# A change to a kernel

A Trainium2 kernel in raw Bass. Each change is traced through the code before it is run; then its result is given, and at the end why.

## The inputs

From the reference program:

~~~python
kernel_name = 'mk_rec_standalone_d1_rec_r8_31b990'
~~~

The reference program's inputs, by name, type and shape:

~~~text
r_numerical: float32 [512, 13]
r_cat_features: int32 [26, 512]
L0_rec_tables: float32 [26, 6250, 128]
L0_rec_w_wide: float32 [13, 1]
L0_rec_b_wide: float32 [1]
L0_rec_W1: float32 [3341, 256]
L0_rec_b1: float32 [256]
L0_rec_W2: float32 [256, 128]
L0_rec_b2: float32 [128]
L0_rec_W3: float32 [128, 1]
L0_rec_b3: float32 [1]
~~~

## The kernel

This version passes the check below.

~~~python
from contextlib import ExitStack
import concourse.bass as bass
from concourse import mybir
F32 = mybir.dt.float32
I32 = mybir.dt.int32
U8 = mybir.dt.uint8
ALU = mybir.AluOpType
ACT = mybir.ActivationFunctionType
P = 128
LATE_TABLES = (23, 24)
LATE = len(LATE_TABLES)
SLOTS = 4
BY_SYNC = [(0, 2), (0, 3)]
BY_SCALAR = [(0, 1)]
REGS = 32
ROWS_A_STEP = 4
PICK_TABLE = 12
PICK_FROM = 2
PICK_RING = 6
PICK_PIECE = 4
W1_CUTS = [0, 2, 8, 17, 26]
def build(nc, num, cat, tables, w_wide, b_wide, W1, b1, W2, b2, W3, b3, out):
    B, NUM = num.shape
    T, V, D = tables.shape
    H1, H2 = W2.shape
    CH = B // P
    KH = H1 // P
    K0 = NUM + 1
    BODY = T - LATE
    TILES = LATE * CH
    ROW = D * 4
    PER = V // P
    REST = V - PER * P
    BLOCKS = PER + 1
    PW = (CH - PICK_FROM) * P
    PC = PICK_FROM * P
    PIECES = PER // PICK_PIECE + 1
    assert 0 < REST <= P and PER % PICK_PIECE == 0
    assert LATE == 2 and B == CH * P and D == P and H2 == P and KH == 2 and T * CH <= P and W1_CUTS[-1] == T
    assert all(t == 0 for t, c in BY_SYNC + BY_SCALAR)
    OTHERS = [t for t in range(2, T) if t not in LATE_TABLES]
    HALVES = {t: [(t, lo, lo + CH // 2) for lo in range(0, CH, CH // 2)] for t in OTHERS}
    HALVES[PICK_TABLE].remove((PICK_TABLE, PICK_FROM, CH))
    PARTS = [(1, 0, CH)] + [part for t in OTHERS[:-4] for part in HALVES[t]] + [(0, 0, CH - 1)]
    PARTS += [part for t in OTHERS[-4:-2] for part in HALVES[t]] + [(0, CH - 1, CH)]
    PARTS += [part for t in OTHERS[-2:] for part in HALVES[t]]
    LAST = len(PARTS)
    assert sum(hi - lo for t, lo, hi in PARTS) == BODY * CH - (CH - PICK_FROM) and PARTS[0][1:] == (0, CH)
    PICK_PARTS = (4, LAST - 16)
    PICK_END = LAST - 15
    def blocks(i):
        lo, hi = PICK_PARTS
        return range((i - lo) * BLOCKS // (hi - lo), (i + 1 - lo) * BLOCKS // (hi - lo)) if lo <= i < hi else range(0)
    def rows_apart(t, c):
        return (t, c) in BY_SYNC + BY_SCALAR
    BODY_TILES = [(0, 0)] + [(t, c) for t, lo, hi in PARTS for c in range(lo, hi) if (t, c) != (0, 0) and not rows_apart(t, c)]
    def part_of(t, c):
        return next(i for i, (u, lo, hi) in enumerate(PARTS) if u == t and lo <= c < hi)
    def by_pool(i):
        t, lo, hi = PARTS[i]
        return sum(not rows_apart(t, c) for c in range(lo, hi))
    rows = tables.rearrange("t v d -> (t v) d")
    row_bytes = tables.bitcast(U8).rearrange("t v d -> t (v d)")
    ctx = ExitStack()
    with ctx:
        def sb(name, shape, dt=F32):
            return ctx.enter_context(nc.sbuf_tensor(name, shape, dt))
        def bank(name):
            return ctx.enter_context(nc.psum_tensor(name, [P, 512], F32))
        def sem(name):
            return ctx.enter_context(nc.semaphore(name))
        def chunk(c):
            return slice(c * P, (c + 1) * P)
        def late_turn(n):
            return turn[(LAST + n) % 2][:, 0:P]
        def total_of(c):
            return total[c % 2][:, 0:D]
        first_cat = sb("first_cat", [P, 1], I32)
        first_lim = sb("first_lim", [P, 1])
        first_neg = sb("first_neg", [P, 1])
        first_row = sb("first_row", [P, 1], I32)
        cat_sb = sb("cat_sb", [T * CH, P], I32)
        cat_lim = sb("cat_lim", [T * CH, P])
        cat_neg = sb("cat_neg", [T * CH, P])
        cat_row = sb("cat_row", [T * CH, P])
        cat_byte = sb("cat_byte", [T * CH, P], I32)
        base = sb("base", [P, T, CH], I32)
        row_idx = sb("row_idx", [P, T * CH], I32)
        ident = sb("ident", [P, P])
        w1 = sb("w1", [P, T, H1])
        w1_num = sb("w1_num", [NUM, H1])
        vec_rows = sb("vec_rows", [KH + 2, P])
        vec_cols = sb("vec_cols", [P, KH + 2])
        b1_col, b2_col, w3_col = vec_cols[:, 0:KH], vec_cols[:, KH:KH + 1], vec_cols[:, KH + 1:KH + 2]
        ones = sb("ones", [P, D])
        w3_wide = sb("w3_wide", [P, D])
        w_wide_sb = sb("w_wide_sb", [K0, 1])
        w2 = sb("w2", [P, KH, H2])
        b3_sb = sb("b3_sb", [P, 1])
        table_warm = sb("table_warm", [1, 1])
        num_sb = sb("num_sb", [P, CH, K0])
        num_t = sb("num_t", [K0, B])
        wide = sb("wide", [P, CH])
        emb = sb("emb", [P, T, CH, D])
        emb_t = sb("emb_t", [P, SLOTS, B])
        emb_sum = sb("emb_sum", [P, B])
        late_t = sb("late_t", [P, TILES, P])
        h1 = sb("h1", [P, KH, B])
        h2 = sb("h2", [H2, B])
        late_sum = sb("late_sum", [P, CH, D])
        y = sb("y", [P, CH, D])
        block_rows = sb("block_rows", [P, BLOCKS, D])
        pick_cat = sb("pick_cat", [P, PW], I32)
        pick_lim = sb("pick_lim", [P, PW])
        pick_neg = sb("pick_neg", [P, PW])
        pick_row = sb("pick_row", [P, PW])
        row_int = sb("row_int", [P, BLOCKS], I32)
        row_no = sb("row_no", [P, BLOCKS])
        hot = sb("hot", [P, PICK_RING, PW])
        pick_t = sb("pick_t", [P, PW])
        first_layer = [bank(f"first_layer{k}") for k in range(KH)]
        turn = [bank(f"turn{i}") for i in range(2)]
        mlp = [bank(f"mlp{i}") for i in range(2)]
        total = [bank(f"total{i}") for i in range(2)]
        idx_bank, num_bank = mlp
        pick_bank = total[0]
        wide_cols, vec_place = mlp[0][:, 0:CH], mlp[1][:, 0:KH + 2]
        first_loaded = sem("first_loaded")
        cat_loaded = sem("cat_loaded")
        num_loaded = sem("num_loaded")
        w1_num_loaded = sem("w1_num_loaded")
        small_loaded = sem("small_loaded")
        w1_loaded = [sem(f"w1_loaded{i}") for i in range(len(W1_CUTS) - 1)]
        ident_steps = sem("ident_steps")
        base_ready = sem("base_ready")
        ones_ready = sem("ones_ready")
        vecs_ready = sem("vecs_ready")
        w3_ready = sem("w3_ready")
        first_steps = sem("first_steps")
        cat_steps = sem("cat_steps")
        index_turned = sem("index_turned")
        rows_ready = sem("rows_ready")
        bytes_ready = sem("bytes_ready")
        fetched = {tile: sem(f"fetched{tile[0]}_{tile[1]}") for tile in BY_SYNC + BY_SCALAR}
        pick_cat_loaded = sem("pick_cat_loaded")
        blocks_loaded = [sem(f"blocks_loaded{i}") for i in range(PIECES)]
        row_int_ready = sem("row_int_ready")
        row_no_ready = sem("row_no_ready")
        pick_steps = sem("pick_steps")
        hot_ready = sem("hot_ready")
        hot_used = sem("hot_used")
        pick_copied = sem("pick_copied")
        pick_added = sem("pick_added")
        num_turned = sem("num_turned")
        num_copied = sem("num_copied")
        wide_done = sem("wide_done")
        vecs_turned = sem("vecs_turned")
        wide_ready = sem("wide_ready")
        gathered = [sem(f"gathered{t}_{lo}") for t, lo, hi in PARTS]
        turned = sem("turned")
        copied = sem("copied")
        added = sem("added")
        used = sem("used")
        late_gathered = [sem(f"late_gathered{n}") for n in range(TILES)]
        late_turned = sem("late_turned")
        late_copied = sem("late_copied")
        late_summed = sem("late_summed")
        h1_low_done = sem("h1_low_done")
        h1_high_done = sem("h1_high_done")
        h1_low_ready = sem("h1_low_ready")
        h1_high_ready = sem("h1_high_ready")
        h2_done = sem("h2_done")
        h2_ready = sem("h2_ready")
        final_done = sem("final_done")
        y_ready = sem("y_ready")
        stored = sem("stored")
        SMALL = 7
        def load_piece(eng, i):
            lo, hi = i * PICK_PIECE, (i + 1) * PICK_PIECE
            if hi <= PER:
                eng.dma_start(block_rows[:, lo:hi, :],
                              tables[PICK_TABLE, 0:PER * P, :].rearrange("(p j) d -> p j d", j=PER)[:, lo:hi, :]
                              ).then_inc(blocks_loaded[i], 16)
            else:
                eng.dma_start(block_rows[0:REST, PER, :], tables[PICK_TABLE, PER * P:V, :]).then_inc(blocks_loaded[i], 16)
        def load_places(eng, t, c, lo):
            regs = [eng.alloc_register(f"at{c}_{lo + i}") for i in range(REGS)]
            eng.load(regs, cat_byte[t * CH + c:t * CH + c + 1, lo:lo + REGS])
            return regs
        def fetch_row(eng, reg, t, c, b):
            at = eng.snap(reg, donate=True, min_val=0, max_val=(V - 1) * ROW)
            eng.dma_start(emb[b:b + 1, t, c, :].bitcast(U8), row_bytes[t:t + 1, bass.ds(at, ROW)]
                          ).then_inc(fetched[t, c], 16)
        block = ctx.enter_context(nc.Block())
        @block.sync
        def _(sp):
            with nc.allow_non_contiguous_dma(reason="one index for each partition"):
                sp.dma_start(first_cat[:, :], cat[0:1, 0:P].rearrange("a p -> p a")).then_inc(first_loaded, 16)
            for i, loaded in enumerate(w1_loaded):
                lo, hi = W1_CUTS[i], W1_CUTS[i + 1]
                sp.dma_start(w1[:, lo:hi, :], W1[NUM + lo * D:NUM + hi * D, :].rearrange("(t d) n -> d t n", d=D)
                             ).then_inc(loaded, 16)
            sp.wait_ge(bytes_ready, 1)
            for t, c in BY_SYNC:
                for lo in range(0, P, REGS):
                    regs = load_places(sp, t, c, lo)
                    for i in range(REGS):
                        fetch_row(sp, regs[i], t, c, lo + i)
                    del regs
            for c in range(CH):
                sp.wait_ge(y_ready, c + 1)
                sp.dma_start(out[chunk(c), :], y[:, c, :]).then_inc(stored, 16)
            sp.wait_ge(stored, 16 * CH)
        @block.gpsimd
        def _(gp):
            nc.gpsimd.memset(ident[:, :], 0.0).then_inc(ident_steps, 1)
            gp.wait_ge(ident_steps, 1)
            nc.gpsimd.affine_select(out=ident[:, :], in_=ident[:, :], compare_op=ALU.not_equal, fill=1.0,
                                    base=0, pattern=[[-1, P]], channel_multiplier=1).then_inc(ident_steps, 1)
            nc.gpsimd.iota(base[:, :, :], pattern=[[V, T], [0, CH]], base=0,
                           channel_multiplier=0).then_inc(base_ready, 1)
            nc.gpsimd.iota(row_int[:, 0:PER], pattern=[[1, PER]], base=0, channel_multiplier=PER
                           ).then_inc(row_int_ready, 1)
            nc.gpsimd.iota(row_int[:, PER:BLOCKS], pattern=[[1, 1]], base=PER * P, channel_multiplier=1
                           ).then_inc(row_int_ready, 1)
            def gather(t, c, index, landed):
                nc.gpsimd.indirect_dma_start(emb[:, t, c, :], None, rows, bass.IndirectOffsetOnAxis(ap=index, axis=0)
                                             ).then_inc(landed, 16)
            def column(t, c):
                return row_idx[:, t * CH + c:t * CH + c + 1]
            gp.wait_ge(first_steps, 3)
            gather(0, 0, first_row[:, :], gathered[part_of(0, 0)])
            gp.wait_ge(rows_ready, 1)
            for t, c in BODY_TILES[1:]:
                gather(t, c, column(t, c), gathered[part_of(t, c)])
            for n in range(TILES):
                c, g = divmod(n, LATE)
                gather(LATE_TABLES[g], c, column(LATE_TABLES[g], c), late_gathered[n])
        @block.tensor
        def _(pe):
            pe.wait_ge(ident_steps, 2)
            pe.wait_ge(cat_steps, 3)
            nc.tensor.transpose(idx_bank[:, 0:T * CH], cat_row[:, :],
                                ident[0:T * CH, 0:T * CH]).then_inc(index_turned, 1)
            pe.wait_ge(num_loaded, 16)
            pe.wait_ge(ones_ready, 1)
            for c in range(CH):
                mm = nc.tensor.transpose(num_bank[0:K0, chunk(c)], num_sb[:, c, :], ident[:, :])
            mm.then_inc(num_turned, 1)
            pe.wait_ge(num_copied, 1)
            pe.wait_ge(w1_num_loaded, 16)
            for k in range(KH):
                nc.tensor.matmul(first_layer[k][:, :], w1_num[:, chunk(k)], num_t[0:NUM, :], start=True, stop=True)
            pe.wait_ge(small_loaded, 16 * SMALL)
            for c in range(CH):
                mm = nc.tensor.matmul(wide_cols[:, c:c + 1], num_t[:, chunk(c)], w_wide_sb[:, :],
                                      start=True, stop=True)
            mm.then_inc(wide_done, 1)
            nc.tensor.transpose(vec_place, vec_rows[:, :],
                                ident[0:KH + 2, 0:KH + 2]).then_inc(vecs_turned, 1)
            def turn_part(i):
                t, lo, hi = PARTS[i]
                if by_pool(i):
                    pe.wait_ge(gathered[i], 16 * by_pool(i))
                if i >= 2:
                    pe.wait_ge(added, i - 1)
                for c in range(lo, hi):
                    if (t, c) in fetched:
                        pe.wait_ge(fetched[t, c], 16 * P)
                    mm = nc.tensor.transpose(turn[i % 2][:, chunk(c)], emb[:, t, c, :], ident[:, :])
                mm.then_inc(turned, 1)
            def wait_w1(t, seen=set()):
                part = max(i for i, lo in enumerate(W1_CUTS) if lo <= t)
                if part not in seen:
                    pe.wait_ge(w1_loaded[part], 16)
                    seen.add(part)
            def sum_part(i):
                t, lo, hi = PARTS[i]
                cols = slice(lo * P, hi * P)
                wait_w1(t)
                pe.wait_ge(copied, i + 1)
                for k in range(KH):
                    mm = nc.tensor.matmul(first_layer[k][:, cols], w1[:, t, chunk(k)], emb_t[:, i % SLOTS, cols],
                                          start=False, stop=False, skip_group_check=True)
                mm.then_inc(used, 1)
            def pick_block(j):
                if j % PICK_PIECE == 0:
                    pe.wait_ge(blocks_loaded[j // PICK_PIECE], 16)
                pe.wait_ge(hot_ready, j + 1)
                n = P if j < PER else REST
                mm = nc.tensor.matmul(pick_bank[:, 0:PW], block_rows[0:n, j, :], hot[0:n, j % PICK_RING, :],
                                      start=(j == 0), stop=(j == PER))
                mm.then_inc(hot_used, 1)
            def sum_picked():
                pe.wait_ge(pick_copied, 1)
                for k in range(KH):
                    nc.tensor.matmul(first_layer[k][:, PC:B], w1[:, PICK_TABLE, chunk(k)], pick_t[:, :],
                                     start=False, stop=False, skip_group_check=True)
            for i in range(LAST):
                turn_part(i)
                for j in blocks(i):
                    pick_block(j)
                sum_part(i)
                if i == PICK_END:
                    sum_picked()
            def turn_tile(n):
                c, g = divmod(n, LATE)
                pe.wait_ge(late_gathered[n], 16)
                if n < 2:
                    pe.wait_ge(added, LAST - 1 + n)
                else:
                    pe.wait_ge(late_copied, n - 1)
                nc.tensor.transpose(late_turn(n), emb[:, LATE_TABLES[g], c, :], ident[:, :]
                                    ).then_inc(late_turned, 1)
            def sum_tile(n):
                c, g = divmod(n, LATE)
                pe.wait_ge(late_copied, n + 1)
                for k, (done, ready) in enumerate([(h1_low_done, h1_low_ready), (h1_high_done, h1_high_ready)]):
                    if c >= 1 and g == 0:
                        pe.wait_ge(ready, c)
                    mm = nc.tensor.matmul(first_layer[k][:, chunk(c)], w1[:, LATE_TABLES[g], chunk(k)], late_t[:, n, :],
                                          start=False, stop=False, skip_group_check=True)
                    if g == LATE - 1:
                        mm.then_inc(done, 1)
            def begin_total(c):
                if c == 0:
                    pe.wait_ge(added, LAST)
                    pe.wait_ge(pick_added, 1)
                if c >= 2:
                    pe.wait_ge(y_ready, c - 1)
                nc.tensor.matmul(total_of(c), emb_sum[:, chunk(c)], ident[:, :],
                                 start=True, stop=False, skip_group_check=True)
            def add_late(c):
                pe.wait_ge(late_summed, c + 1)
                nc.tensor.matmul(total_of(c), ident[:, :], late_sum[:, c, :],
                                 start=False, stop=False, skip_group_check=True)
            def layer2(c):
                for k, ready in enumerate([h1_low_ready, h1_high_ready]):
                    pe.wait_ge(ready, c + 1)
                    mm = nc.tensor.matmul(mlp[c % 2][:, 0:P], w2[:, k, :], h1[:, k, chunk(c)],
                                          start=(k == 0), stop=(k == KH - 1))
                mm.then_inc(h2_done, 1)
            def layer3(c):
                pe.wait_ge(h2_ready, c + 1)
                if c == 0:
                    pe.wait_ge(w3_ready, 1)
                nc.tensor.matmul(total_of(c), h2[:, chunk(c)], w3_wide[:, :],
                                 start=False, stop=True, skip_group_check=True).then_inc(final_done, 1)
            for c in range(CH):
                n = c * LATE
                turn_tile(n)
                if c >= 1:
                    add_late(c - 1)
                    layer2(c - 1)
                sum_tile(n)
                turn_tile(n + 1)
                begin_total(c)
                if c >= 1:
                    layer3(c - 1)
                sum_tile(n + 1)
            add_late(CH - 1)
            layer2(CH - 1)
            layer3(CH - 1)
        @block.vector
        def _(dve):
            nc.vector.memset(num_sb[:, :, NUM:K0], 1.0).then_inc(ones_ready, 1)
            nc.vector.memset(ones[:, :], 1.0).then_inc(ones_ready, 1)
            dve.wait_ge(first_loaded, 16)
            nc.vector.tensor_scalar(first_lim[:, :], first_cat[:, :], float(-V), float(V - 1), ALU.max, ALU.min
                                    ).then_inc(first_steps, 1)
            dve.wait_ge(cat_loaded, 16)
            nc.vector.tensor_scalar(cat_lim[:, :], cat_sb[:, :], float(-V), float(V - 1), ALU.max, ALU.min
                                    ).then_inc(cat_steps, 1)
            dve.wait_ge(first_steps, 1)
            nc.vector.tensor_scalar(first_neg[:, :], first_lim[:, :], 0.0, float(V), ALU.is_lt, ALU.mult
                                    ).then_inc(first_steps, 1)
            dve.wait_ge(cat_steps, 1)
            nc.vector.tensor_scalar(cat_neg[:, :], cat_lim[:, :], 0.0, float(V), ALU.is_lt, ALU.mult
                                    ).then_inc(cat_steps, 1)
            dve.wait_ge(first_steps, 2)
            nc.vector.tensor_tensor(first_row[:, :], first_neg[:, :], first_lim[:, :], ALU.add
                                    ).then_inc(first_steps, 1)
            dve.wait_ge(cat_steps, 2)
            nc.vector.tensor_tensor(cat_row[:, :], cat_neg[:, :], cat_lim[:, :], ALU.add).then_inc(cat_steps, 1)
            dve.wait_ge(base_ready, 1)
            dve.wait_ge(index_turned, 1)
            nc.vector.tensor_tensor(row_idx[:, :], idx_bank[:, 0:T * CH], base[:, :, :].rearrange("p t c -> p (t c)"),
                                    ALU.add).then_inc(rows_ready, 1)
            nc.vector.tensor_scalar(cat_byte[:, :], cat_row[:, :], float(ROW), None, ALU.mult).then_inc(bytes_ready, 1)
            dve.wait_ge(num_turned, 1)
            nc.vector.tensor_copy(num_t[:, :], num_bank[0:K0, :]).then_inc(num_copied, 1)
            dve.wait_ge(wide_done, 1)
            dve.wait_ge(small_loaded, 16 * SMALL)
            nc.vector.tensor_scalar(wide[:, :], wide_cols, 0.0, b3_sb[:, 0:1], ALU.max, ALU.add
                                    ).then_inc(wide_ready, 1)
            dve.wait_ge(vecs_turned, 1)
            nc.vector.tensor_copy(vec_cols[:, :], vec_place).then_inc(vecs_ready, 1)
            dve.wait_ge(vecs_ready, 1)
            dve.wait_ge(ones_ready, 2)
            nc.vector.tensor_scalar(w3_wide[:, :], ones[:, :], w3_col, None, ALU.mult).then_inc(w3_ready, 1)
            dve.wait_ge(row_int_ready, 2)
            nc.vector.tensor_copy(row_no[:, :], row_int[:, :]).then_inc(row_no_ready, 1)
            dve.wait_ge(pick_cat_loaded, 16)
            nc.vector.tensor_scalar(pick_lim[:, :], pick_cat[:, :], float(-V), float(V - 1), ALU.max, ALU.min
                                    ).then_inc(pick_steps, 1)
            dve.wait_ge(pick_steps, 1)
            nc.vector.tensor_scalar(pick_neg[:, :], pick_lim[:, :], 0.0, float(V), ALU.is_lt, ALU.mult
                                    ).then_inc(pick_steps, 1)
            dve.wait_ge(pick_steps, 2)
            nc.vector.tensor_tensor(pick_row[:, :], pick_neg[:, :], pick_lim[:, :], ALU.add).then_inc(pick_steps, 1)
            dve.wait_ge(pick_steps, 3)
            dve.wait_ge(row_no_ready, 1)
            def hot_block(j):
                if j >= PICK_RING:
                    dve.wait_ge(hot_used, j - PICK_RING + 1)
                nc.vector.tensor_scalar(hot[:, j % PICK_RING, :], pick_row[:, :], row_no[:, j:j + 1], None, ALU.is_equal
                                        ).then_inc(hot_ready, 1)
            for j in blocks(PICK_PARTS[0]):
                hot_block(j)
            for i, (_, lo, hi) in enumerate(PARTS):
                cols = slice(lo * P, hi * P)
                dve.wait_ge(copied, i + 1)
                if i == 0:
                    nc.vector.tensor_copy(emb_sum[:, :], turn[0][:, :]).then_inc(added, 1)
                else:
                    dve.wait_ge(added, i)
                    if i > PICK_END:
                        dve.wait_ge(pick_added, 1)
                    nc.vector.tensor_tensor(emb_sum[:, cols], turn[i % 2][:, cols], emb_sum[:, cols], ALU.add
                                            ).then_inc(added, 1)
                if i >= PICK_PARTS[0]:
                    for j in blocks(i + 1):
                        hot_block(j)
                if i == PICK_END:
                    dve.wait_ge(pick_copied, 1)
                    dve.wait_ge(added, i + 1)
                    nc.vector.tensor_tensor(emb_sum[:, PC:B], pick_bank[:, 0:PW], emb_sum[:, PC:B], ALU.add
                                            ).then_inc(pick_added, 1)
            def relu_h1_high(c):
                dve.wait_ge(h1_high_done, c + 1)
                nc.vector.tensor_scalar(h1[:, 1, chunk(c)], first_layer[1][:, chunk(c)], b1_col[:, 1:2], 0.0,
                                        ALU.add, ALU.max).then_inc(h1_high_ready, 1)
            def relu_h2(c):
                dve.wait_ge(h2_done, c + 1)
                nc.vector.tensor_scalar(h2[:, chunk(c)], mlp[c % 2][:, 0:P], b2_col, 0.0, ALU.add, ALU.max
                                        ).then_inc(h2_ready, 1)
            def sum_late(c):
                for n in range(c * LATE, (c + 1) * LATE):
                    dve.wait_ge(late_gathered[n], 16)
                nc.vector.tensor_tensor(late_sum[:, c, :], emb[:, LATE_TABLES[0], c, :], emb[:, LATE_TABLES[1], c, :], ALU.add
                                        ).then_inc(late_summed, 1)
            for c in range(CH):
                sum_late(c)
                relu_h1_high(c)
                relu_h2(c)
        @block.scalar
        def _(act):
            act.dma_start(cat_sb[:, :], cat.rearrange("t (c p) -> (t c) p", p=P)).then_inc(cat_loaded, 16)
            act.wait_ge(ones_ready, 1)
            act.dma_start(num_sb[:, :, 0:NUM], num.rearrange("(c p) k -> p c k", p=P)).then_inc(num_loaded, 16)
            act.dma_start(w1_num[:, :], W1[0:NUM, :]).then_inc(w1_num_loaded, 16)
            act.dma_start(w_wide_sb[0:NUM, :], w_wide).then_inc(small_loaded, 16)
            act.dma_start(w_wide_sb[NUM:K0, :], b_wide.unsqueeze(0)).then_inc(small_loaded, 16)
            act.dma_start(b3_sb[:, :], b3.partition_broadcast(P)).then_inc(small_loaded, 16)
            act.dma_start(vec_rows[0:KH, :], b1.rearrange("(k p) -> k p", p=P)).then_inc(small_loaded, 16)
            act.dma_start(vec_rows[KH:KH + 1, :], b2.unsqueeze(0)).then_inc(small_loaded, 16)
            act.dma_start(vec_rows[KH + 1:KH + 2, :], W3.rearrange("p a -> a p")).then_inc(small_loaded, 16)
            act.dma_start(w2[:, :, :], W2.rearrange("(k p) n -> p k n", p=P)).then_inc(small_loaded, 16)
            act.dma_start(pick_cat[:, :], cat[PICK_TABLE, PC:B].partition_broadcast(P)).then_inc(pick_cat_loaded, 16)
            act.wait_ge(ident_steps, 2)
            nc.scalar.activation(table_warm[:, :], ident[0:1, 0:1], ACT.Sigmoid)
            act.wait_ge(bytes_ready, 1)
            places = [(t, c, b) for t, c in BY_SCALAR for b in range(P)]
            regs = []
            for i, (_, lo, hi) in enumerate(PARTS):
                cols = slice(lo * P, hi * P)
                act.wait_ge(turned, i + 1)
                if i >= SLOTS:
                    act.wait_ge(used, i - SLOTS + 1)
                nc.scalar.copy(emb_t[:, i % SLOTS, cols], turn[i % 2][:, cols]).then_inc(copied, 1)
                if i == PICK_PARTS[1] - 1:
                    act.wait_ge(hot_used, BLOCKS)
                    nc.scalar.copy(pick_t[:, :], pick_bank[:, 0:PW]).then_inc(pick_copied, 1)
                if i < PIECES:
                    load_piece(act, i)
                for t, c, b in places[i * ROWS_A_STEP:(i + 1) * ROWS_A_STEP]:
                    if b % REGS == 0:
                        regs = load_places(act, t, c, b)
                    fetch_row(act, regs.pop(0), t, c, b)
            def copy_tile(n):
                act.wait_ge(late_turned, n + 1)
                nc.scalar.copy(late_t[:, n, :], late_turn(n)).then_inc(late_copied, 1)
            def relu_h1_low(c):
                act.wait_ge(h1_low_done, c + 1)
                nc.scalar.activation(h1[:, 0, chunk(c)], first_layer[0][:, chunk(c)], ACT.Relu,
                                     bias=b1_col[:, 0:1]).then_inc(h1_low_ready, 1)
            def squash(c):
                act.wait_ge(final_done, c + 1)
                nc.scalar.activation(y[:, c, :], total_of(c), ACT.Sigmoid,
                                     bias=wide[:, c:c + 1]).then_inc(y_ready, 1)
            act.wait_ge(vecs_ready, 1)
            act.wait_ge(wide_ready, 1)
            for c in range(CH):
                copy_tile(c * LATE)
                copy_tile(c * LATE + 1)
                if c >= 1:
                    squash(c - 1)
                relu_h1_low(c)
            squash(CH - 1)
_NAMES = ["r_numerical", "r_cat_features", "L0_rec_tables", "L0_rec_w_wide", "L0_rec_b_wide", "L0_rec_W1",
          "L0_rec_b1", "L0_rec_W2", "L0_rec_b2", "L0_rec_W3", "L0_rec_b3"]
def kernel(**inputs):
    import numpy as np
    import concourse.bacc as bacc
    from concourse import mybir
    from concourse.bass_utils import run_bass_kernel_spmd
    nc = bacc.Bacc("TRN2", target_bir_lowering=False, num_devices=1)
    arrays, args = {}, []
    for name in _NAMES:
        a = np.ascontiguousarray(inputs[name])
        arrays[f"in_{name}"] = a
        args.append(nc.dram_tensor(f"in_{name}", a.shape, mybir.dt.from_np(a.dtype), kind="ExternalInput").ap())
    shape = (inputs["r_numerical"].shape[0], inputs["L0_rec_tables"].shape[2])
    args.append(nc.dram_tensor("out", shape, mybir.dt.float32, kind="ExternalOutput").ap())
    build(nc, *args)
    result = run_bass_kernel_spmd(nc, [arrays], core_ids=[0])
    return result.results[0]["out"]
~~~

## The check

Each version is built for the chip and then run in the instruction-level simulator with its race detector on. The run must end, and the outputs must be finite and agree with the reference within bounds. A version can fail by a data race, a semaphore race, a deadlock, NaN or inf, wrong values, a read of memory that it has not written, or a refusal by the build. The simulator fills memory that was never written with NaN and refuses most reads of bytes that still belong to an earlier tile. The race detector takes semaphore waits and drains, with what follows from them, as order. Queue order serves between TensorE's matmuls and transposes, except in the row-tile case below; on another engine it does not order a compute instruction's write after an earlier compute instruction's read, whatever the distance. It also counts as data races, when nothing orders them, two engines on one PSUM bank and 32-partition quadrant, reads included; two matmuls from different row tiles of one tiling mode into one bank and quadrant; and two Pool instructions in which different Q7 cores both read or both write the same 16 partitions, the cores being counted from each operand's start partition. A wait on an engine's compute instruction covers its earlier compute instructions. Most reads of SBUF or PSUM bytes last written under another tensor's name are refused, padding included.

## Change 1, to the kernel above

~~~diff
--- before.py
+++ after.py
@@ -9,13 +9,13 @@
 P = 128
 LATE_TABLES = (23, 24)
 LATE = len(LATE_TABLES)
-SLOTS = 4
+SLOTS = 6
 BY_SYNC = [(0, 2), (0, 3)]
 BY_SCALAR = [(0, 1)]
 REGS = 32
 ROWS_A_STEP = 4
 PICK_TABLE = 12
-PICK_FROM = 2
+PICK_HALF = 1
 PICK_RING = 6
 PICK_PIECE = 4
 W1_CUTS = [0, 2, 8, 17, 26]
@@ -32,33 +32,34 @@
     PER = V // P
     REST = V - PER * P
     BLOCKS = PER + 1
-    PW = (CH - PICK_FROM) * P
-    PC = PICK_FROM * P
+    HALF = CH // 2
+    HW = HALF * P
     PIECES = PER // PICK_PIECE + 1
     assert 0 < REST <= P and PER % PICK_PIECE == 0
     assert LATE == 2 and B == CH * P and D == P and H2 == P and KH == 2 and T * CH <= P and W1_CUTS[-1] == T
     assert all(t == 0 for t, c in BY_SYNC + BY_SCALAR)
-    OTHERS = [t for t in range(2, T) if t not in LATE_TABLES]
-    HALVES = {t: [(t, lo, lo + CH // 2) for lo in range(0, CH, CH // 2)] for t in OTHERS}
-    HALVES[PICK_TABLE].remove((PICK_TABLE, PICK_FROM, CH))
-    PARTS = [(1, 0, CH)] + [part for t in OTHERS[:-4] for part in HALVES[t]] + [(0, 0, CH - 1)]
-    PARTS += [part for t in OTHERS[-4:-2] for part in HALVES[t]] + [(0, CH - 1, CH)]
-    PARTS += [part for t in OTHERS[-2:] for part in HALVES[t]]
+    OTHERS = [t for t in range(1, T) if t not in LATE_TABLES]
+    PARTS = [(t, q) for t in OTHERS[:-4] for q in range(2)] + [(0, 0)]
+    PARTS += [(t, q) for t in OTHERS[-4:-2] for q in range(2)] + [(0, 1)]
+    PARTS += [(t, q) for t in OTHERS[-2:] for q in range(2)]
+    PARTS.remove((PICK_TABLE, PICK_HALF))
     LAST = len(PARTS)
-    assert sum(hi - lo for t, lo, hi in PARTS) == BODY * CH - (CH - PICK_FROM) and PARTS[0][1:] == (0, CH)
+    assert HALF == 2 and LAST == BODY * 2 - 1 and PARTS[0][1] == 0 and PARTS[1][1] == 1
     PICK_PARTS = (4, LAST - 16)
     PICK_END = LAST - 15
+    def tiles(i):
+        t, q = PARTS[i]
+        return [(t, q + 2 * j) for j in range(HALF)]
     def blocks(i):
         lo, hi = PICK_PARTS
         return range((i - lo) * BLOCKS // (hi - lo), (i + 1 - lo) * BLOCKS // (hi - lo)) if lo <= i < hi else range(0)
     def rows_apart(t, c):
         return (t, c) in BY_SYNC + BY_SCALAR
-    BODY_TILES = [(0, 0)] + [(t, c) for t, lo, hi in PARTS for c in range(lo, hi) if (t, c) != (0, 0) and not rows_apart(t, c)]
+    BODY_TILES = [(0, 0)] + [tile for i in range(LAST) for tile in tiles(i) if tile != (0, 0) and not rows_apart(*tile)]
     def part_of(t, c):
-        return next(i for i, (u, lo, hi) in enumerate(PARTS) if u == t and lo <= c < hi)
+        return PARTS.index((t, c % 2))
     def by_pool(i):
-        t, lo, hi = PARTS[i]
-        return sum(not rows_apart(t, c) for c in range(lo, hi))
+        return sum(not rows_apart(t, c) for t, c in tiles(i))
     rows = tables.rearrange("t v d -> (t v) d")
     row_bytes = tables.bitcast(U8).rearrange("t v d -> t (v d)")
     ctx = ExitStack()
@@ -73,8 +74,12 @@
             return slice(c * P, (c + 1) * P)
         def late_turn(n):
             return turn[(LAST + n) % 2][:, 0:P]
-        def total_of(c):
-            return total[c % 2][:, 0:D]
+        def first_half(k, q):
+            return first_layer[k][q][:, 0:HW]
+        def first_chunk(k, c):
+            return first_layer[k][c % 2][:, chunk(c // 2)]
+        def sum_chunk(c):
+            return emb_sum[:, c % 2, chunk(c // 2)]
         first_cat = sb("first_cat", [P, 1], I32)
         first_lim = sb("first_lim", [P, 1])
         first_neg = sb("first_neg", [P, 1])
@@ -102,29 +107,28 @@
         num_t = sb("num_t", [K0, B])
         wide = sb("wide", [P, CH])
         emb = sb("emb", [P, T, CH, D])
-        emb_t = sb("emb_t", [P, SLOTS, B])
-        emb_sum = sb("emb_sum", [P, B])
+        emb_t = sb("emb_t", [P, SLOTS, HW])
+        emb_sum = sb("emb_sum", [P, 2, HW])
         late_t = sb("late_t", [P, TILES, P])
         h1 = sb("h1", [P, KH, B])
         h2 = sb("h2", [H2, B])
         late_sum = sb("late_sum", [P, CH, D])
         y = sb("y", [P, CH, D])
         block_rows = sb("block_rows", [P, BLOCKS, D])
-        pick_cat = sb("pick_cat", [P, PW], I32)
-        pick_lim = sb("pick_lim", [P, PW])
-        pick_neg = sb("pick_neg", [P, PW])
-        pick_row = sb("pick_row", [P, PW])
+        pick_cat = sb("pick_cat", [P, HW], I32)
+        pick_lim = sb("pick_lim", [P, HW])
+        pick_neg = sb("pick_neg", [P, HW])
+        pick_row = sb("pick_row", [P, HW])
         row_int = sb("row_int", [P, BLOCKS], I32)
         row_no = sb("row_no", [P, BLOCKS])
-        hot = sb("hot", [P, PICK_RING, PW])
-        pick_t = sb("pick_t", [P, PW])
-        first_layer = [bank(f"first_layer{k}") for k in range(KH)]
+        hot = sb("hot", [P, PICK_RING, HW])
+        pick_t = sb("pick_t", [P, HW])
+        first_layer = [[bank(f"first_layer{k}_{q}") for q in range(2)] for k in range(KH)]
         turn = [bank(f"turn{i}") for i in range(2)]
-        mlp = [bank(f"mlp{i}") for i in range(2)]
-        total = [bank(f"total{i}") for i in range(2)]
-        idx_bank, num_bank = mlp
-        pick_bank = total[0]
-        wide_cols, vec_place = mlp[0][:, 0:CH], mlp[1][:, 0:KH + 2]
+        mlp, total = bank("mlp"), bank("total")
+        idx_bank, num_bank = mlp, total
+        pick_bank = total
+        wide_cols, vec_place = mlp[:, 0:CH], total[:, 0:KH + 2]
         first_loaded = sem("first_loaded")
         cat_loaded = sem("cat_loaded")
         num_loaded = sem("num_loaded")
@@ -156,7 +160,7 @@
         wide_done = sem("wide_done")
         vecs_turned = sem("vecs_turned")
         wide_ready = sem("wide_ready")
-        gathered = [sem(f"gathered{t}_{lo}") for t, lo, hi in PARTS]
+        gathered = [sem(f"gathered{t}_{q}") for t, q in PARTS]
         turned = sem("turned")
         copied = sem("copied")
         added = sem("added")
@@ -249,8 +253,10 @@
             mm.then_inc(num_turned, 1)
             pe.wait_ge(num_copied, 1)
             pe.wait_ge(w1_num_loaded, 16)
-            for k in range(KH):
-                nc.tensor.matmul(first_layer[k][:, :], w1_num[:, chunk(k)], num_t[0:NUM, :], start=True, stop=True)
+            for q in range(2):
+                cols = num_t[0:NUM, :].rearrange("n (j q p) -> n q j p", j=HALF, q=2)[:, q, :, :]
+                for k in range(KH):
+                    nc.tensor.matmul(first_half(k, q), w1_num[:, chunk(k)], cols, start=True, stop=True)
             pe.wait_ge(small_loaded, 16 * SMALL)
             for c in range(CH):
                 mm = nc.tensor.matmul(wide_cols[:, c:c + 1], num_t[:, chunk(c)], w_wide_sb[:, :],
@@ -259,15 +265,14 @@
             nc.tensor.transpose(vec_place, vec_rows[:, :],
                                 ident[0:KH + 2, 0:KH + 2]).then_inc(vecs_turned, 1)
             def turn_part(i):
-                t, lo, hi = PARTS[i]
                 if by_pool(i):
                     pe.wait_ge(gathered[i], 16 * by_pool(i))
                 if i >= 2:
                     pe.wait_ge(added, i - 1)
-                for c in range(lo, hi):
+                for j, (t, c) in enumerate(tiles(i)):
                     if (t, c) in fetched:
                         pe.wait_ge(fetched[t, c], 16 * P)
-                    mm = nc.tensor.transpose(turn[i % 2][:, chunk(c)], emb[:, t, c, :], ident[:, :])
+                    mm = nc.tensor.transpose(turn[i % 2][:, chunk(j)], emb[:, t, c, :], ident[:, :])
                 mm.then_inc(turned, 1)
             def wait_w1(t, seen=set()):
                 part = max(i for i, lo in enumerate(W1_CUTS) if lo <= t)
@@ -275,12 +280,11 @@
                     pe.wait_ge(w1_loaded[part], 16)
                     seen.add(part)
             def sum_part(i):
-                t, lo, hi = PARTS[i]
-                cols = slice(lo * P, hi * P)
+                t, q = PARTS[i]
                 wait_w1(t)
                 pe.wait_ge(copied, i + 1)
                 for k in range(KH):
-                    mm = nc.tensor.matmul(first_layer[k][:, cols], w1[:, t, chunk(k)], emb_t[:, i % SLOTS, cols],
+                    mm = nc.tensor.matmul(first_half(k, q), w1[:, t, chunk(k)], emb_t[:, i % SLOTS, :],
                                           start=False, stop=False, skip_group_check=True)
                 mm.then_inc(used, 1)
             def pick_block(j):
@@ -288,19 +292,22 @@
                     pe.wait_ge(blocks_loaded[j // PICK_PIECE], 16)
                 pe.wait_ge(hot_ready, j + 1)
                 n = P if j < PER else REST
-                mm = nc.tensor.matmul(pick_bank[:, 0:PW], block_rows[0:n, j, :], hot[0:n, j % PICK_RING, :],
+                mm = nc.tensor.matmul(pick_bank[:, 0:HW], block_rows[0:n, j, :], hot[0:n, j % PICK_RING, :],
                                       start=(j == 0), stop=(j == PER))
                 mm.then_inc(hot_used, 1)
             def sum_picked():
                 pe.wait_ge(pick_copied, 1)
                 for k in range(KH):
-                    nc.tensor.matmul(first_layer[k][:, PC:B], w1[:, PICK_TABLE, chunk(k)], pick_t[:, :],
+                    nc.tensor.matmul(first_half(k, PICK_HALF), w1[:, PICK_TABLE, chunk(k)], pick_t[:, :],
                                      start=False, stop=False, skip_group_check=True)
+            turn_part(0)
             for i in range(LAST):
-                turn_part(i)
+                if i + 1 < LAST:
+                    turn_part(i + 1)
                 for j in blocks(i):
                     pick_block(j)
-                sum_part(i)
+                if i + 1 < LAST:
+                    sum_part(i)
                 if i == PICK_END:
                     sum_picked()
             def turn_tile(n):
@@ -315,10 +322,8 @@
             def sum_tile(n):
                 c, g = divmod(n, LATE)
                 pe.wait_ge(late_copied, n + 1)
-                for k, (done, ready) in enumerate([(h1_low_done, h1_low_ready), (h1_high_done, h1_high_ready)]):
-                    if c >= 1 and g == 0:
-                        pe.wait_ge(ready, c)
-                    mm = nc.tensor.matmul(first_layer[k][:, chunk(c)], w1[:, LATE_TABLES[g], chunk(k)], late_t[:, n, :],
+                for k, done in enumerate([h1_low_done, h1_high_done]):
+                    mm = nc.tensor.matmul(first_chunk(k, c), w1[:, LATE_TABLES[g], chunk(k)], late_t[:, n, :],
                                           start=False, stop=False, skip_group_check=True)
                     if g == LATE - 1:
                         mm.then_inc(done, 1)
@@ -326,38 +331,42 @@
                 if c == 0:
                     pe.wait_ge(added, LAST)
                     pe.wait_ge(pick_added, 1)
-                if c >= 2:
-                    pe.wait_ge(y_ready, c - 1)
-                nc.tensor.matmul(total_of(c), emb_sum[:, chunk(c)], ident[:, :],
+                else:
+                    pe.wait_ge(y_ready, c)
+                nc.tensor.matmul(total[:, 0:D], sum_chunk(c), ident[:, :],
                                  start=True, stop=False, skip_group_check=True)
             def add_late(c):
                 pe.wait_ge(late_summed, c + 1)
-                nc.tensor.matmul(total_of(c), ident[:, :], late_sum[:, c, :],
+                nc.tensor.matmul(total[:, 0:D], ident[:, :], late_sum[:, c, :],
                                  start=False, stop=False, skip_group_check=True)
             def layer2(c):
                 for k, ready in enumerate([h1_low_ready, h1_high_ready]):
                     pe.wait_ge(ready, c + 1)
-                    mm = nc.tensor.matmul(mlp[c % 2][:, 0:P], w2[:, k, :], h1[:, k, chunk(c)],
+                    mm = nc.tensor.matmul(mlp[:, 0:P], w2[:, k, :], h1[:, k, chunk(c)],
                                           start=(k == 0), stop=(k == KH - 1))
                 mm.then_inc(h2_done, 1)
             def layer3(c):
                 pe.wait_ge(h2_ready, c + 1)
                 if c == 0:
                     pe.wait_ge(w3_ready, 1)
-                nc.tensor.matmul(total_of(c), h2[:, chunk(c)], w3_wide[:, :],
+                nc.tensor.matmul(total[:, 0:D], h2[:, chunk(c)], w3_wide[:, :],
                                  start=False, stop=True, skip_group_check=True).then_inc(final_done, 1)
+            turn_tile(0)
+            sum_part(LAST - 1)
             for c in range(CH):
                 n = c * LATE
-                turn_tile(n)
+                turn_tile(n + 1)
+                sum_tile(n)
                 if c >= 1:
+                    begin_total(c - 1)
                     add_late(c - 1)
                     layer2(c - 1)
-                sum_tile(n)
-                turn_tile(n + 1)
-                begin_total(c)
+                if c + 1 < CH:
+                    turn_tile(n + 2)
+                sum_tile(n + 1)
                 if c >= 1:
                     layer3(c - 1)
-                sum_tile(n + 1)
+            begin_total(CH - 1)
             add_late(CH - 1)
             layer2(CH - 1)
             layer3(CH - 1)
@@ -368,18 +377,16 @@
             dve.wait_ge(first_loaded, 16)
             nc.vector.tensor_scalar(first_lim[:, :], first_cat[:, :], float(-V), float(V - 1), ALU.max, ALU.min
                                     ).then_inc(first_steps, 1)
+            nc.vector.tensor_scalar(first_neg[:, :], first_cat[:, :], 0.0, float(V), ALU.is_lt, ALU.mult
+                                    ).then_inc(first_steps, 1)
+            dve.wait_ge(first_steps, 2)
+            nc.vector.tensor_tensor(first_row[:, :], first_neg[:, :], first_lim[:, :], ALU.add
+                                    ).then_inc(first_steps, 1)
             dve.wait_ge(cat_loaded, 16)
             nc.vector.tensor_scalar(cat_lim[:, :], cat_sb[:, :], float(-V), float(V - 1), ALU.max, ALU.min
                                     ).then_inc(cat_steps, 1)
-            dve.wait_ge(first_steps, 1)
-            nc.vector.tensor_scalar(first_neg[:, :], first_lim[:, :], 0.0, float(V), ALU.is_lt, ALU.mult
-                                    ).then_inc(first_steps, 1)
-            dve.wait_ge(cat_steps, 1)
-            nc.vector.tensor_scalar(cat_neg[:, :], cat_lim[:, :], 0.0, float(V), ALU.is_lt, ALU.mult
+            nc.vector.tensor_scalar(cat_neg[:, :], cat_sb[:, :], 0.0, float(V), ALU.is_lt, ALU.mult
                                     ).then_inc(cat_steps, 1)
-            dve.wait_ge(first_steps, 2)
-            nc.vector.tensor_tensor(first_row[:, :], first_neg[:, :], first_lim[:, :], ALU.add
-                                    ).then_inc(first_steps, 1)
             dve.wait_ge(cat_steps, 2)
             nc.vector.tensor_tensor(cat_row[:, :], cat_neg[:, :], cat_lim[:, :], ALU.add).then_inc(cat_steps, 1)
             dve.wait_ge(base_ready, 1)
@@ -400,7 +407,7 @@
             nc.vector.tensor_scalar(w3_wide[:, :], ones[:, :], w3_col, None, ALU.mult).then_inc(w3_ready, 1)
             dve.wait_ge(row_int_ready, 2)
             nc.vector.tensor_copy(row_no[:, :], row_int[:, :]).then_inc(row_no_ready, 1)
-            dve.wait_ge(pick_cat_loaded, 16)
+            dve.wait_ge(pick_cat_loaded, 16 * HALF)
             nc.vector.tensor_scalar(pick_lim[:, :], pick_cat[:, :], float(-V), float(V - 1), ALU.max, ALU.min
                                     ).then_inc(pick_steps, 1)
             dve.wait_ge(pick_steps, 1)
@@ -417,16 +424,15 @@
                                         ).then_inc(hot_ready, 1)
             for j in blocks(PICK_PARTS[0]):
                 hot_block(j)
-            for i, (_, lo, hi) in enumerate(PARTS):
-                cols = slice(lo * P, hi * P)
+            for i, (_, q) in enumerate(PARTS):
                 dve.wait_ge(copied, i + 1)
-                if i == 0:
-                    nc.vector.tensor_copy(emb_sum[:, :], turn[0][:, :]).then_inc(added, 1)
+                if i < 2:
+                    nc.vector.tensor_copy(emb_sum[:, q, :], turn[i][:, 0:HW]).then_inc(added, 1)
                 else:
                     dve.wait_ge(added, i)
                     if i > PICK_END:
                         dve.wait_ge(pick_added, 1)
-                    nc.vector.tensor_tensor(emb_sum[:, cols], turn[i % 2][:, cols], emb_sum[:, cols], ALU.add
+                    nc.vector.tensor_tensor(emb_sum[:, q, :], turn[i % 2][:, 0:HW], emb_sum[:, q, :], ALU.add
                                             ).then_inc(added, 1)
                 if i >= PICK_PARTS[0]:
                     for j in blocks(i + 1):
@@ -434,15 +440,15 @@
                 if i == PICK_END:
                     dve.wait_ge(pick_copied, 1)
                     dve.wait_ge(added, i + 1)
-                    nc.vector.tensor_tensor(emb_sum[:, PC:B], pick_bank[:, 0:PW], emb_sum[:, PC:B], ALU.add
+                    nc.vector.tensor_tensor(emb_sum[:, PICK_HALF, :], pick_bank[:, 0:HW], emb_sum[:, PICK_HALF, :], ALU.add
                                             ).then_inc(pick_added, 1)
             def relu_h1_high(c):
                 dve.wait_ge(h1_high_done, c + 1)
-                nc.vector.tensor_scalar(h1[:, 1, chunk(c)], first_layer[1][:, chunk(c)], b1_col[:, 1:2], 0.0,
+                nc.vector.tensor_scalar(h1[:, 1, chunk(c)], first_chunk(1, c), b1_col[:, 1:2], 0.0,
                                         ALU.add, ALU.max).then_inc(h1_high_ready, 1)
             def relu_h2(c):
                 dve.wait_ge(h2_done, c + 1)
-                nc.vector.tensor_scalar(h2[:, chunk(c)], mlp[c % 2][:, 0:P], b2_col, 0.0, ALU.add, ALU.max
+                nc.vector.tensor_scalar(h2[:, chunk(c)], mlp[:, 0:P], b2_col, 0.0, ALU.add, ALU.max
                                         ).then_inc(h2_ready, 1)
             def sum_late(c):
                 for n in range(c * LATE, (c + 1) * LATE):
@@ -466,21 +472,23 @@
             act.dma_start(vec_rows[KH:KH + 1, :], b2.unsqueeze(0)).then_inc(small_loaded, 16)
             act.dma_start(vec_rows[KH + 1:KH + 2, :], W3.rearrange("p a -> a p")).then_inc(small_loaded, 16)
             act.dma_start(w2[:, :, :], W2.rearrange("(k p) n -> p k n", p=P)).then_inc(small_loaded, 16)
-            act.dma_start(pick_cat[:, :], cat[PICK_TABLE, PC:B].partition_broadcast(P)).then_inc(pick_cat_loaded, 16)
+            for j in range(HALF):
+                c = PICK_HALF + 2 * j
+                act.dma_start(pick_cat[:, chunk(j)], cat[PICK_TABLE, chunk(c)].partition_broadcast(P)
+                              ).then_inc(pick_cat_loaded, 16)
             act.wait_ge(ident_steps, 2)
             nc.scalar.activation(table_warm[:, :], ident[0:1, 0:1], ACT.Sigmoid)
             act.wait_ge(bytes_ready, 1)
             places = [(t, c, b) for t, c in BY_SCALAR for b in range(P)]
             regs = []
-            for i, (_, lo, hi) in enumerate(PARTS):
-                cols = slice(lo * P, hi * P)
+            for i in range(LAST):
                 act.wait_ge(turned, i + 1)
                 if i >= SLOTS:
                     act.wait_ge(used, i - SLOTS + 1)
-                nc.scalar.copy(emb_t[:, i % SLOTS, cols], turn[i % 2][:, cols]).then_inc(copied, 1)
+                nc.scalar.copy(emb_t[:, i % SLOTS, :], turn[i % 2][:, 0:HW]).then_inc(copied, 1)
                 if i == PICK_PARTS[1] - 1:
                     act.wait_ge(hot_used, BLOCKS)
-                    nc.scalar.copy(pick_t[:, :], pick_bank[:, 0:PW]).then_inc(pick_copied, 1)
+                    nc.scalar.copy(pick_t[:, :], pick_bank[:, 0:HW]).then_inc(pick_copied, 1)
                 if i < PIECES:
                     load_piece(act, i)
                 for t, c, b in places[i * ROWS_A_STEP:(i + 1) * ROWS_A_STEP]:
@@ -492,11 +500,11 @@
                 nc.scalar.copy(late_t[:, n, :], late_turn(n)).then_inc(late_copied, 1)
             def relu_h1_low(c):
                 act.wait_ge(h1_low_done, c + 1)
-                nc.scalar.activation(h1[:, 0, chunk(c)], first_layer[0][:, chunk(c)], ACT.Relu,
+                nc.scalar.activation(h1[:, 0, chunk(c)], first_chunk(0, c), ACT.Relu,
                                      bias=b1_col[:, 0:1]).then_inc(h1_low_ready, 1)
             def squash(c):
                 act.wait_ge(final_done, c + 1)
-                nc.scalar.activation(y[:, c, :], total_of(c), ACT.Sigmoid,
+                nc.scalar.activation(y[:, c, :], total[:, 0:D], ACT.Sigmoid,
                                      bias=wide[:, c:c + 1]).then_inc(y_ready, 1)
             act.wait_ge(vecs_ready, 1)
             act.wait_ge(wide_ready, 1)
~~~

### Trace

1. The diff, hunk by hunk.
- Constants: `SLOTS` 4 to 6; `PICK_FROM` becomes `PICK_HALF = 1`.
- `PARTS` become (table, parity q); `tiles(i)` gives chunks q and q+2; `HALF`, `HW`, `part_of`, `by_pool` follow.
- Helpers `first_half`, `first_chunk`, `sum_chunk` replace `total_of`.
- `emb_t` and `emb_sum` are reshaped; the pick buffers are now sized by `HW`. PSUM: four `first_layer[k][q]`, two `turn`, one `mlp`, one `total`. `num_bank`, `pick_bank` and `vec_place` lie in `total`; `idx_bank` and `wide_cols` in `mlp`.
- `gathered` names.
- Numeric matmuls per parity.
- `turn_part`, `sum_part`, `pick_block`, `sum_picked` reindexed; turns run one part ahead; the last `sum_part` moves.
- `sum_tile` loses `pe.wait_ge(ready, c)`.
- `begin_total` waits `y_ready >= c`; the tail loop is reordered.
- VectorE: `first_neg` and `cat_neg` read the raw indices; two waits go.
- `pick_cat_loaded` waits `16 * HALF`; two loads.
- `emb_sum` updates, `relu_h1_high`, `relu_h2`, the ScalarE copies, `relu_h1_low` and `squash` are reindexed.

2. Sizes. `T = 26`, and `HALF == 2` gives CH = 4, B = 512, HW = 256. `OTHERS` has 23 tables: 38 + 1 + 4 + 1 + 4 − 1 = 47 = `BODY * 2 - 1`, so the assert holds. `PICK_PARTS = (4, 31)`, `PICK_END = 32`. Table 12 is in `OTHERS[:-4]`, so the `remove` succeeds. Banks: 4 + 2 + 1 + 1 = 8, exactly full. `emb_t` shrinks from 8 KiB to 6 KiB per partition.

3. Gathers and fetches. After the removal (0,0) is part 37 with tiles (0,0), (0,2), `by_pool` 1. (0,1) is part 42 with tiles (0,1), (0,3), `by_pool` 0. ScalarE issues the 128 rows of (0,1) in steps 0 to 31, well before `turn_part(42)` waits `fetched >= 16 * P`. The counts match.

4. Prologue banks. Does `vec_place` in `total` collide with the `num_t` copy? TensorE waits `num_copied` first. Does `pick_block(0)` overwrite `vec_place` early? It waits `hot_ready >= 1`, a VectorE instruction later than the `vec_cols` copy, which covers it. `wide_cols` in `mlp` follows `num_copied`, later on VectorE than the `row_idx` read. The rearranged `cols` has shape [NUM, 2, 128], 256 moving columns with chunks q and q+2, matching `first_half`. The builder's shape check for a 3-D moving operand is not printed.

5. Index steps. `first_neg` from `first_cat` equals the old value, since clamping to [−V, V−1] keeps the sign. `first_steps >= 2` covers both writers before the add; `cat_steps >= 2` likewise. Two DMAs share `pick_cat_loaded`, and the wait is for the full 32.

6. Body loop, deadlock question. TensorE trip i: `turn_part(i+1)` waits `added >= i`, which is VectorE's add of part i−1, needing `copied >= i` and so `turned >= i`: already issued. VectorE makes `blocks(i+1)` after add i and waits `hot_used` six blocks back, issued in earlier TensorE trips. ScalarE at i = 30 waits `hot_used >= BLOCKS` after copy 30; TensorE trip 30 needs `added >= 30` and the hot blocks from VectorE step 29, neither behind that wait. `load_piece(act, i)` comes after the waits `turned >= i+1` and, from i = 6, `used >= i − 5`. At i = 32 `pick_copied` is already raised. No cycle appears.

7. Body banks. Part i+1 writes `turn[(i+1) % 2]`, last read for part i−1; `added >= i` covers the VectorE read, which itself waited `copied >= i`. Slot `i % 6` waits `used >= i − 5`. Parts 0 and 1 have q = 0 and 1, so both halves of `emb_sum` are first written by copies. Each `first_layer[k][q]` has one `start=True` matmul covering columns 0:256 before any accumulation. The body is ordered.

8. Late turns. `turn_tile(0)` uses `turn[47 % 2] = turn[1]`, last used by part 45; it waits `added >= 46`. `turn_tile(1)` uses `turn[0]`, part 46, and waits `added >= 47`. Later ones wait `late_copied >= n − 1`. These close.

9. The removed wait in `sum_tile`. The old `pe.wait_ge(ready, c)` kept TensorE out of a `first_layer` bank while the relu of chunk c−1 read it. Now chunks c and c−2 share bank `first_layer[k][c % 2]`, at columns 128:256 and 0:128. The Trainium skill, "PSUM — Partial Sum Buffer", states that two engines on one bank and quadrant collide even at disjoint columns. TensorE order:
- c=0: turn1, sum0, turn2, sum1.
- c=1: turn3, sum2, begin0, add0, layer2(0), turn4, sum3, layer3(0).
- c=2: turn5, sum4, begin1, add1, layer2(1), turn6, sum5, layer3(1).
- c=3: turn7, sum6, begin2, add2, layer2(2), sum7, layer3(2); then begin3, add3, layer2(3), layer3(3).

sum2 and sum3 write the q=1 banks while the relus of chunk 0 read q=0: different banks. sum4 writes q=0 after `layer2(0)`, which waited both `ready >= 1`. sum6 writes q=1 after `layer2(1)`, which waited `ready >= 2`. The relus of chunk 2 wait `done >= 3`, raised by the last writes to q=0. `sum_part(46)` precedes sum0 on TensorE, and matmuls complete in program order per the Trainium skill, "TensorE: Matmul & The Clock Gate". The waits in `layer2` replace the removed one.

10. Single `total` bank. `begin_total(0)` waits `pick_added`, whose add waited `pick_copied`, so both readers of `pick_bank` are done. `begin_total(c)` waits `y_ready >= c`, raised by `squash(c−1)`. Between begin and `layer3` no other `start=True` lands in `total`. Is there a cycle? ScalarE order: copy0, copy1, relu0, copy2, copy3, squash0, relu1, copy4, copy5, squash1, relu2. TensorE trip 2: sum4 waits `late_copied >= 5`, so copy4, behind squash0 and relu1. squash0 needs `layer3(0)`, relu1 needs sum3, copy4 needs turn4: all from trip 1. turn5 waits `late_copied >= 4`, copy3, needing turn3. Trip 3: sum6 needs copy6, behind copy5, squash1, relu2, all fed by trip 2. begin3 needs squash2, which needs `layer3(2)` and copy7, both earlier. No cycle.

11. Single `mlp` bank. `layer2(c)` writes after `layer3(c−1)`, which waited `h2_ready >= c`, the relu read of `mlp`. `layer2(0)` follows `add_late(0)`, which waited `late_summed >= 1`, later on VectorE than the `wide_cols` read. VectorE order: sum_late0, high0, h2_0, sum_late1, high1. `relu_h2(0)` needs `layer2(0)`, needing `late_summed >= 1` and high0, both earlier. add1 needs sum_late1, after h2_0: reachable. high1 needs sum3, whose own wait is on ScalarE and which stands on TensorE behind begin0, add0 and layer2(0); the VectorE work these wait for is earlier than high1.

12. Values. `sum_chunk(c)` and `first_chunk(k, c)` both map chunk c to parity c % 2, column block c // 2, as `tiles` does with j. `pick_cat` holds chunks 1 and 3 in blocks 0 and 1, and it is added into parity 1, the part removed. Every table and chunk is counted once.

13. Weighing. No fault was found. The riskiest new access is sum4 writing `first_layer[k][0]` with the `ready` wait gone; `pe.wait_ge(ready, c + 1)` in `layer2(0)` closes it. The remaining risk is a refusal of the 3-D moving operand. The version is expected to pass.

Verdict before the run: it passes the check (chance of passing: 85 in 100).

### Result

The version passed the check.

## Why change 1 passed

A near version failed with a data race:

~~~text
PsumBankConflict: PSUM bank conflict (core 0): Activation READ(first_layer0) and the earlier PE WRITE(first_layer0) both use PSUM bank 0, partitions 0-31, and nothing orders them: the earlier instruction is PE instruction #261 and engine Activation is only synchronized with PE instructions through #260.
Prior Instruction I-1127 :  PE Matmult out=[dt.float32@first_layer0_set+256:[[512, 128], [1, 128]]] in=[dt.float32@late_t_set+128:[[1024, 128], [1, 128]], dt.float32@w1_set+6272:[[6656, 128], [1, 128]]] start_tensor_calc=False stop_tensor_calc=False tile_size=(128, 128) tile_position=(0, 0)  update:S[h1_high_done]++1
[cut]
~~~

From that version to this one (the hunks that bear on the fault; 6 others are left out):

~~~diff
--- before.py
+++ after.py
@@ -75,10 +75,8 @@
         def late_turn(n):
             return turn[(LAST + n) % 2][:, 0:P]
-        def total_of(c):
-            return total[c % 2][:, 0:D]
         def first_half(k, q):
-            return first_layer[q][:, k * HW:(k + 1) * HW]
+            return first_layer[k][q][:, 0:HW]
         def first_chunk(k, c):
-            return first_layer[c % 2][:, k * HW + c // 2 * P:k * HW + (c // 2 + 1) * P]
+            return first_layer[k][c % 2][:, chunk(c // 2)]
         def sum_chunk(c):
             return emb_sum[:, c % 2, chunk(c // 2)]
@@ -126,11 +124,10 @@
         hot = sb("hot", [P, PICK_RING, HW])
         pick_t = sb("pick_t", [P, HW])
-        first_layer = [bank(f"first_layer{q}") for q in range(2)]
+        first_layer = [[bank(f"first_layer{k}_{q}") for q in range(2)] for k in range(KH)]
         turn = [bank(f"turn{i}") for i in range(2)]
-        mlp = [bank(f"mlp{i}") for i in range(2)]
-        total = [bank(f"total{i}") for i in range(2)]
-        idx_bank, num_bank = mlp
-        pick_bank = total[0]
-        wide_cols, vec_place = mlp[0][:, 0:CH], mlp[1][:, 0:KH + 2]
+        mlp, total = bank("mlp"), bank("total")
+        idx_bank, num_bank = mlp, total
+        pick_bank = total
+        wide_cols, vec_place = mlp[:, 0:CH], total[:, 0:KH + 2]
         first_loaded = sem("first_loaded")
         cat_loaded = sem("cat_loaded")
~~~

The change holds because each hidden half keeps its own bank: `first_layer = [[bank(f"first_layer{k}_{q}") ...` with `first_chunk` returning `first_layer[k][c % 2][:, chunk(c // 2)]`.

In `sum_tile`, `h1_low_done` is raised by the k = 0 matmul, and the k = 1 matmul follows it. `relu_h1_low` waits only for `h1_low_done`, so ScalarE may read while that second matmul still writes.

The near version packed both halves into `first_layer[c % 2]` at columns `k * HW`. Its message names I-1127: output `first_layer0_set+256` (k = 1, chunk 0), `late_t_set+128` (tile 1), `w1_set+6272` (24 × 256 + 128: table 24, upper half), updating `h1_high_done`. Activation is synchronized through #260 only, likely the k = 0 matmul, and the write is #261.

The deciding rule stands in the message and in the Trainium skill, "PSUM — Partial Sum Buffer": two engines on one bank and 32-partition quadrant collide even at disjoint columns. With a bank per k, as the original kernel's `first_layer[k]` also had, the read and the write are in different banks.

Chunks c and c − 2 still share a bank. `pe.wait_ge(ready, c + 1)` in `layer2` comes before the later chunk's first `sum_tile` in TensorE order, and that replaces the removed wait. A run on the chip: not run.

The trace in hindsight. Step 9 decided it: `layer2(0)` and `layer2(1)` wait both `ready` semaphores before sum4 and sum6 re-enter a bank. It did not test the pair that broke the near version, `relu_h1_low` against the k = 1 matmul of the same `sum_tile`; the bank per k that closes this was only listed. The result settles the doubt of steps 4 and 13: the build accepts the 3-D moving operand `cols`. Step 6's "issued in earlier TensorE trips" rested on `BLOCKS`, which is 49 with `V = 6250` from the inputs. The counts 47, 37, 42 and 8 banks recount correctly.

To carry over. When a change regroups matmul outputs among PSUM banks, list for each ScalarE or VectorE read which matmul raises its semaphore, and check every later matmul into the same bank and quadrant, the very next one included, whatever its columns.
